# A change to a kernel

A Trainium2 kernel in Tile. Each change is traced through the code before it is run; then its result is given, and at the end why.

## The inputs

From the reference program:

~~~python
kernel_name = 'mk_seq_preln_d2_jaxref_r4_9938b0'
~~~

The reference program's inputs, by name, type and shape:

~~~text
L0_attn_x: float32 [4, 1024, 256]
L0_attn_W_qkv: float32 [256, 768]
L0_attn_W_out: float32 [256, 256]
L0_ffn_gate_w: float32 [256, 8]
L0_ffn_gate_b: float32 [8]
L0_ffn_rw1: float32 [8, 256, 512]
L0_ffn_rb1: float32 [8, 512]
L0_ffn_rw2: float32 [8, 256, 512]
L0_ffn_rb2: float32 [8, 512]
L0_ffn_rw3: float32 [8, 512, 256]
L0_ffn_rb3: float32 [8, 256]
L0_ffn_sw1: float32 [2, 256, 512]
L0_ffn_sb1: float32 [2, 512]
L0_ffn_sw2: float32 [2, 256, 512]
L0_ffn_sb2: float32 [2, 512]
L0_ffn_sw3: float32 [2, 512, 256]
L0_ffn_sb3: float32 [2, 256]
L1_attn_wq: float32 [256, 256]
L1_attn_bq: float32 [256]
L1_attn_wk: float32 [256, 256]
L1_attn_bk: float32 [256]
L1_attn_wv: float32 [256, 256]
L1_attn_bv: float32 [256]
L1_attn_wo: float32 [256, 256]
L1_attn_bo: float32 [256]
L1_attn_gamma: float32 [256]
L1_attn_beta: float32 [256]
L1_ffn_gate_w: float32 [256, 8]
L1_ffn_experts: float32 [8, 256, 256]
~~~

## The kernel

This version passes the check below. Parts that the changes do not touch are left out, as marked.

~~~python
from contextlib import ExitStack
import concourse.bass as bass
import concourse.tile as tile
from concourse import mybir
from concourse._compat import with_exitstack
from concourse.masks import make_identity
F32 = mybir.dt.float32
F32R = mybir.dt.float32r
BF16 = mybir.dt.bfloat16
I32 = mybir.dt.int32
U32 = mybir.dt.uint32
AF = mybir.ActivationFunctionType
ALU = mybir.AluOpType
AX = mybir.AxisListType
PSUM = bass.MemoryType.PSUM
P = 128
D = 256
NB = 4
S = 1024
NT = NB * S // P
UT = 4
UN = UT * P
NU = NT // UT
H = 16
DH = 16
WIN = 64
# ... lines 27 to 29 left out
CAP = S // E
EPS = 1e-5
CLIP = 1e-6
NEG = -1e30
@with_exitstack
def two_layers(
# ... lines 36 to 38 left out
    w_qkv: bass.AP,
# ... lines 40 to 67 left out
):
    nc = tc.nc
    mm = nc.tensor.matmul
    const = ctx.enter_context(tc.tile_pool(name="const", bufs=1))
    small = ctx.enter_context(tc.tile_pool(name="small", bufs=3))
    work = ctx.enter_context(tc.tile_pool(name="work", bufs=3))
    psa = ctx.enter_context(tc.tile_pool(name="psa", bufs=3, space=PSUM))
    psb = ctx.enter_context(tc.tile_pool(name="psb", bufs=1, space=PSUM))
    def two_banks():
        return psa.tile([P, 1024], F32, tag="two", name="two")
    def acc_bank():
        return psb.tile([P, 512], F32, tag="acc", name="acc")
    def misc_bank():
        return psb.tile([P, 512], F32, tag="misc", name="misc")
    def one_bank():
        turns.append(0)
        return acc_bank() if len(turns) % 2 else misc_bank()
# ... lines 85 to 88 left out
    for i in range(NT):
        xt = const.tile([P, D], F32, tag=f"x{i}", name=f"x{i}")
        nc.sync.dma_start(out=xt, in_=x_rows[i * P : (i + 1) * P, :])
        x_t.append(xt)
    ident = const.tile([P, P], F32, tag="ident", name="ident")
    make_identity(nc, ident)
    identb = const.tile([P, P], BF16, tag="identb", name="identb")
    make_identity(nc, identb)
# ... lines 97 to 100 left out
    nc.gpsimd.affine_select(
        out=dsel,
        in_=dsel,
        compare_op=ALU.not_equal,
        fill=1.0,
        base=-DH,
        pattern=[[-32, 4], [0, 32]],
        channel_multiplier=1,
    )
    minus_row = const.tile([P, 1], F32, tag="minus_row", name="minus_row")
    nc.vector.tensor_reduce(minus_row, dsel, AX.X, ALU.max, negate=True)
    def normalise(*args, **kw):
        for _ in normalise_steps(*args, **kw):
            pass
    def normalise_steps(
        u: int, xnT, base: int, keep=None, each=None, into=None, bank=one_bank
    ):
        mv = small.tile([P, UT, 2], F32, tag="mv", name="mv")
        for j in range(UT):
            st = small.tile([P, 6], F32, tag="st", name="st")
            nc.vector.bn_stats(st, x_t[u * UT + j])
            nc.vector.bn_aggr(mv[:, j, :], st)
        std = small.tile([P, UT], F32, tag="std", name="std")
        nc.scalar.activation(std, mv[:, :, 1], AF.Sqrt, bias=eps_t)
        rstd = small.tile([P, UT], F32, tag="rstd", name="rstd")
        nc.vector.reciprocal(rstd, std)
        if keep is not None:
            nc.gpsimd.tensor_copy(keep[:, u * UT : (u + 1) * UT, 0], mv[:, :, 0])
            nc.gpsimd.tensor_copy(keep[:, u * UT : (u + 1) * UT, 1], rstd)
        yield
        for j in range(UT):
            i = u * UT + j
            xn = into(i) if into else work.tile([P, D], F32, tag="xn", name="xn")
            nc.vector.tensor_scalar(
                xn, x_t[i], mv[:, j, 0:1], rstd[:, j : j + 1], ALU.subtract, ALU.mult
            )
            if each is not None:
                each(i, xn)
            tp = bank()
            for kc in range(2):
                nc.tensor.transpose(tp[:, kc * P : (kc + 1) * P], xn[:, kc * P : (kc + 1) * P], ident)
            nc.scalar.copy(
                xnT[:, :, (i - base) * P : (i - base + 1) * P],
                tp[:, : 2 * P].rearrange("p (k t) -> p k t", k=2),
            )
            yield
    with ExitStack() as lc:
        wpool = lc.enter_context(tc.tile_pool(name="a0_w", bufs=1))
        pool = lc.enter_context(tc.tile_pool(name="a0", bufs=2))
        ST = S // P
        WK = WIN + P
        wv_t = wpool.tile([P, 2, D], F32, name="wv0_t")
# ... lines 153 to 221 stand in the diff
                    j = 2 * jp + jj
                    for kc in range(2):
                        mm(
                            ps[:, jj * 512 : jj * 512 + D],
                            lhsT=xnT[:, kc, j * P : (j + 1) * P],
                            rhs=wv_t[:, kc, :],
                            start=(kc == 0),
# ... lines 229 to 235 stand in the diff
                        ps[:, jj * 512 : jj * 512 + D].rearrange("p (h d) -> p h d", d=DH),
                    )
                    vals[u * UT + 2 * jp + jj] = v
                yield
        def products(mask, lo: int, n: int, gp: int, left, l0: int, right, r0: int):
# ... lines 241 to 260 stand in the diff
            return [
                sc.rearrange("p (r c) -> p r c", r=2)[:, :, : 2 * WK].rearrange(
                    "p r (g c) -> p r g c", g=2
# ... lines 264 to 302 stand in the diff
                g = 2 * gp + gg
                for r in range(4):
                    mm(
                        oT_ps[32 * r : 32 * r + 32, g * P : (g + 1) * P],
                        lhsT=vals[i][:, 4 * g + r, :],
                        rhs=pt[:, r, gg, :P],
                        start=True,
                        stop=(before is None),
                        skip_group_check=True,
                    )
                if before is None:
                    continue
                for r in range(4):
                    mm(
                        oT_ps[32 * r : 32 * r + 32, g * P : g * P + WIN],
                        lhsT=vals[i - 1][:, 4 * g + r, :],
                        rhs=before[:, r, gg, P:],
                        start=False,
                        stop=True,
                        skip_group_check=True,
                    )
        def put_out(i: int, oT):
            ps = misc_bank()
            for g in range(4):
                nc.tensor.transpose(ps[:, g * P : (g + 1) * P], oT[:, g * P : (g + 1) * P], ident)
            by_head = ps.rearrange("p (h c) -> p h c", h=H)
            rec = small.tile([P, H, 1], F32, tag="rec0", name="rec0")
            nc.vector.reciprocal(rec[:, :, 0], by_head[:, :, DH])
            c = pool.tile([P, D], F32, tag="ctx", name="ctx0")
            nc.vector.tensor_tensor(
                c.rearrange("p (h d) -> p h d", h=H),
                by_head[:, :, :DH],
                rec.to_broadcast([P, H, DH]),
                ALU.mult,
            )
            yield
            ps = misc_bank()
            for kc in range(2):
                nc.tensor.transpose(ps[:, kc * P : (kc + 1) * P], c[:, kc * P : (kc + 1) * P], ident)
            cT = pool.tile([P, 2, P], F32, tag="cT", name="cT0")
            nc.scalar.copy(cT.rearrange("p k t -> p (k t)"), ps[:, :D])
            yield
            y_ps = misc_bank()
            for kc in range(2):
                mm(y_ps[:, :D], lhsT=cT[:, kc, :], rhs=wo_t[:, kc, :], start=(kc == 0), stop=(kc == 1))
            nc.vector.tensor_tensor(x_t[i], x_t[i], y_ps[:, :D], ALU.add)
        AHEAD = 3
        between = []
        def some(n: int):
            for _ in range(n):
                if between and next(between[0], between) is between:
                    between.pop(0)
        for _ in project(0):
            pass
        between.append(project(1))
        for i in range(AHEAD):
            for gp in range(2):
                maxima(i, gp)
# ... lines 361 to 367 stand in the diff
                        pass
# ... lines 369 to 390 stand in the diff
    with ExitStack() as lc:
        wpool = lc.enter_context(tc.tile_pool(name="f0_w", bufs=1))
        epool = lc.enter_context(tc.tile_pool(name="f0_e", bufs=2))
        pool = lc.enter_context(tc.tile_pool(name="f0", bufs=2))
        xnT = wpool.tile([P, 2, NT * P], F32, name="xnT_f0")
        dram = lc.enter_context(tc.tile_pool(name="f0_d", bufs=1, space=bass.MemoryType.DRAM))
        NE = E + 2
        BT = 2 * P
        NBLK = NT * P * 2 // BT + E - 1
        NSHARE = NT * P // BT
        xs_d = dram.tile([NBLK * BT, D], F32, name="xs_d")
        ys_d = dram.tile([NBLK * BT, D], F32, name="ys_d")
        zeros = wpool.tile([P, 1, D], F32, name="zeros")
        nc.gpsimd.memset(zeros, 0.0)
        xs_fill = xs_d[:, :].rearrange("(p n r) d -> n p r d", p=P, r=13)
        for n in range(NBLK * 2 // 13):
            nc.sync.dma_start(out=xs_fill[n], in_=zeros.to_broadcast([P, 13, D]))
        gw = wpool.tile([P, 2, E], F32, name="gw")
        nc.sync.dma_start(out=gw, in_=gate0_w.rearrange("(k p) e -> p k e", p=P))
        gb = wpool.tile([P, E], F32, name="gb")
        nc.gpsimd.dma_start(out=gb, in_=gate0_b.partition_broadcast(P))
        b3 = wpool.tile([NE, D], F32, name="b3")
        nc.sync.dma_start(out=b3[:E], in_=rb3)
        nc.sync.dma_start(out=b3[E:], in_=sb3)
        bT = []
        for n, (rb, sb) in enumerate(((rb1, sb1), (rb2, sb2))):
            b_raw = wpool.tile([NE, FF], F32, name=f"b_raw{n}")
            nc.sync.dma_start(out=b_raw[:E], in_=rb)
            nc.sync.dma_start(out=b_raw[E:], in_=sb)
            ps = one_bank()
            for f in range(NF):
                nc.tensor.transpose(
                    ps[:, f * 16 : f * 16 + NE], b_raw[:, f * P : (f + 1) * P], ident[:NE, :NE]
                )
            bt = wpool.tile([P, NF, NE], F32, name=f"bT{n}")
            nc.vector.tensor_copy(
                bt, ps[:, : NF * 16].rearrange("p (f e) -> p f e", f=NF)[:, :, :NE]
            )
            bT.append(bt)
        down_i = wpool.tile([P, E], I32, name="down_i")
        nc.gpsimd.iota(down_i, pattern=[[-1, E]], base=E, channel_multiplier=0)
        down = wpool.tile([P, 1, E], F32, name="down")
        nc.vector.tensor_copy(down[:, 0, :], down_i)
        down_b = down.to_broadcast([P, UT, E])
        before_m = wpool.tile([P, P], BF16, name="before_m")
        nc.gpsimd.memset(before_m, 1.0)
        nc.gpsimd.affine_select(
            out=before_m, in_=before_m, compare_op=ALU.is_ge, fill=0.0,
            base=-1, pattern=[[1, P]], channel_multiplier=-1,
        )
        ones_b = wpool.tile([P, P], BF16, name="ones_b")
        nc.gpsimd.memset(ones_b, 1.0)
        full_i = wpool.tile([P, NSHARE], I32, name="full_i")
        nc.gpsimd.iota(full_i, pattern=[[BT, NSHARE]], base=0, channel_multiplier=0)
# ... lines 445 to 447 left out
        nc.gpsimd.iota(blk_i, pattern=[[1, NBLK]], base=0, channel_multiplier=0)
# ... lines 449 to 451 left out
        nc.vector.tensor_scalar(number, down, -1.0, float(E), ALU.mult, ALU.add)
        share = wpool.tile([P, NT, NE], F32, name="share")
        nc.gpsimd.memset(share, 0.5)
        picked = [wpool.tile([P, NT, E], F32, name=f"picked{k}") for k in range(2)]
        weight = [wpool.tile([P, NT, 1], F32, name=f"weight{k}") for k in range(2)]
        marks = wpool.tile([P, NT, E], BF16, name="marks")
        xn_all = []
        def gate(u: int):
            ps = one_bank()
            for j in range(UT):
                i = u * UT + j
                for kc in range(2):
                    mm(
                        ps[:, j * E : (j + 1) * E],
                        lhsT=xnT[:, kc, i * P : (i + 1) * P],
# ... lines 467 to 470 left out
            us = slice(u * UT, (u + 1) * UT)
            def t3(name):
                return small.tile([P, UT, E], F32, tag=name, name=name)
            def t2(name):
                return small.tile([P, UT, 1], F32, tag=name, name=name)
# ... lines 476 to 479 left out
            v.tensor_tensor(
# ... lines 481 to 483 left out
                ALU.add,
            )
            m = t2("m")
            v.tensor_reduce(m[:, :, 0], lg, AX.X, ALU.max)
# ... lines 488 to 491 left out
            v.tensor_reduce(sm[:, :, 0], pr, AX.X, ALU.add)
            rs = t2("rs")
            v.reciprocal(rs, sm)
            v.tensor_tensor(pr, pr, wide(rs), ALU.mult)
            left = pr
            for k in range(2):
                mk = weight[k][:, us]
                v.tensor_reduce(mk[:, :, 0], left, AX.X, ALU.max)
                eq = t3(f"eq{k}")
                v.tensor_tensor(eq, left, wide(mk), ALU.is_equal)
                v.tensor_tensor(eq, eq, down_b, ALU.mult)
                ck = t2(f"ck{k}")
                v.tensor_reduce(ck[:, :, 0], eq, AX.X, ALU.max)
                one = picked[k][:, us]
                v.tensor_tensor(one, eq, wide(ck), ALU.is_equal)
                if k == 0:
                    left = t3("left")
                    v.scalar_tensor_tensor(left, one, -2.0, pr, ALU.mult, ALU.add)
            both = marks[:, us]
            v.tensor_tensor(both, picked[0][:, us], picked[1][:, us], ALU.add)
            v.tensor_tensor(share[:, us, :E], both, pr, ALU.mult)
            ps = one_bank()
            for j in range(UT):
                nc.tensor.transpose(
                    ps[:NE, j * P : (j + 1) * P], share[:, u * UT + j, :], ident
                )
            shT = pool.tile([NE, UN], F32, tag="act", name="shT", bufs=3)
            nc.scalar.copy(shT, ps[:NE, :])
            for j in range(UT):
                ps = one_bank()
                mm(ps[:, :D], lhsT=shT[:, j * P : (j + 1) * P], rhs=b3, start=True, stop=True)
                xt = x_t[u * UT + j]
                v.tensor_tensor(xt, xt, ps[:, :D], ALU.add)
        def kept_rows(i: int):
            xn_all.append(wpool.tile([P, D], F32, name=f"xn_kept{i}"))
# ... lines 527 to 535 left out
        def shared(e: int, weights, u: int):
            w1_t, w2_t, w3_t = weights
            cols = slice(u * UN, (u + 1) * UN)
            glu = pool.tile([P, NF, UN], F32, tag="glu", name="glu")
            for f in range(NF):
                ps = two_banks()
                for n, w_t in enumerate((w1_t, w2_t)):
                    for kc in range(2):
                        mm(
                            ps[:, n * 512 : (n + 1) * 512],
                            lhsT=w_t[:, kc, f * P : (f + 1) * P],
                            rhs=xnT[:, kc, cols],
# ... lines 548 to 550 left out
                act = pool.tile([P, UN], F32, tag="act", name="act", bufs=3)
                nc.scalar.activation(act, ps[:, :512], AF.Silu, bias=bT[0][:, f, e : e + 1])
                nc.vector.scalar_tensor_tensor(
                    glu[:, f, :], ps[:, 512:], bT[1][:, f, e : e + 1], act, ALU.add, ALU.mult
                )
            for jp in range(UT // 2):
                ps = one_bank()
                for jj in range(2):
                    j = 2 * jp + jj
                    for f in range(NF):
                        mm(
# ... lines 562 to 567 left out
                for jj in range(2):
                    i = u * UT + 2 * jp + jj
                    nc.vector.scalar_tensor_tensor(
# ... lines 571 to 574 left out
                        ALU.mult,
                        ALU.add,
                    )
        first = load_expert(sw1[0], sw2[0], sw3[0])
        for u in range(NU):
            normalise(u, xnT, 0, into=kept_rows)
# ... lines 581 to 583 left out
        ps = one_bank()
        pos_ps = ps[:, : (NT + 1) * E].rearrange("p (i e) -> p i e", e=E)
        mm(
            pos_ps[:, :NT, :], lhsT=before_m, rhs=marks, start=True, stop=False,
            skip_group_check=True,
        )
        for i in range(NT):
            mm(
                pos_ps[:, i + 1 :, :],
                lhsT=ones_b,
                rhs=marks[:, i : i + 1, :].to_broadcast([P, NT - i, E]),
                start=False,
                stop=(i == NT - 1),
                skip_group_check=True,
            )
        pos = wpool.tile([P, NT + 1, E], F32, name="pos")
# ... lines 600 to 602 left out
        v.tensor_tensor(
            over,
            pos[:, NT, :].unsqueeze(2).to_broadcast([P, E, NSHARE]),
# ... lines 606 to 609 left out
        v.tensor_reduce(blocks, over, AX.X, ALU.add)
        ends = blocks
        for step in (1, 2, 4):
            sums = wpool.tile([P, E], F32, name=f"ends{step}")
            v.tensor_copy(sums[:, :step], ends[:, :step])
            v.tensor_tensor(sums[:, step:], ends[:, step:], ends[:, :-step], ALU.add)
            ends = sums
        begins = wpool.tile([P, 1, E], F32, name="begins")
        v.tensor_tensor(begins[:, 0, :], ends, blocks, ALU.subtract)
        v.tensor_scalar(begins, begins, float(BT), None, ALU.mult)
        v.tensor_tensor(
            pos[:, :NT, :], pos[:, :NT, :], begins.to_broadcast([P, NT, E]), ALU.add
        )
        slots = []
        for k in range(2):
            v.tensor_tensor(picked[k], picked[k], pos[:, :NT, :], ALU.mult)
            slot_f = wpool.tile([P, NT], F32, name=f"slot_f{k}")
            v.tensor_reduce(slot_f, picked[k], AX.X, ALU.add)
            slot = wpool.tile([P, NT], I32, name=f"slot{k}")
            v.tensor_copy(slot, slot_f)
            slots.append(slot)
# ... lines 631 to 638 left out
        v.tensor_reduce(owner[:, :, 0], past, AX.X, ALU.add)
# ... lines 640 to 649 left out
        for n in range(2):
            bb = wpool.tile([P, NF, NBLK], F32, name=f"b_blk{n}")
            for f in range(NF):
                by_e = pool.tile([P, NBLK, E], F32, tag="by_e", name="by_e", bufs=1)
                v.tensor_tensor(
                    by_e, past, bT[n][:, f : f + 1, :E].to_broadcast([P, NBLK, E]), ALU.mult
                )
                v.tensor_reduce(bb[:, f, :], by_e, AX.X, ALU.add)
            b_blk.append(bb)
        for i in range(NT):
# ... lines 660 to 673 left out
        for n in range(NBLK):
# ... lines 675 to 678 left out
            xb = pool.tile([P, 2, D], F32, tag="xb", name="xb", bufs=2)
# ... lines 680 to 683 left out
            for kc in range(2):
                for a in range(2):
                    nc.tensor.transpose(
                        ps[:, (2 * kc + a) * P : (2 * kc + a + 1) * P],
                        xb[:, a, kc * P : (kc + 1) * P],
                        ident,
                    )
            xbT = pool.tile([P, 2, BT], F32, tag="xbT", name="xbT")
            nc.scalar.copy(xbT.rearrange("p k t -> p (k t)"), ps)
            glu = pool.tile([P, NF, BT], F32, tag="glu", name="glu_b")
            for fp in range(NF // 2):
                ps = two_banks()
                for m, w_t in enumerate((w1_t, w2_t)):
                    for ff in range(2):
                        f = 2 * fp + ff
                        for kc in range(2):
                            mm(
                                ps[:, (2 * m + ff) * BT : (2 * m + ff + 1) * BT],
                                lhsT=w_t[:, kc, f * P : (f + 1) * P],
# ... lines 703 to 706 left out
                for ff in range(2):
                    f = 2 * fp + ff
                    act = pool.tile([P, BT], F32, tag="act", name="act_b", bufs=3)
# ... lines 710 to 712 left out
                    nc.vector.scalar_tensor_tensor(
# ... lines 714 to 717 left out
                        ALU.add,
                        ALU.mult,
                    )
            ps = one_bank()
            for a in range(2):
                for f in range(NF):
                    mm(
# ... lines 725 to 738 left out
        for i in range(NT):
            for k in range(2):
                yr = pool.tile([P, D], F32, tag="yr0", name="yr0", bufs=3)
# ... lines 742 to 747 left out
                nc.vector.scalar_tensor_tensor(
                    x_t[i], yr, weight[k][:, i, :], x_t[i], ALU.mult, ALU.add
                )
    with ExitStack() as lc:
        wpool = lc.enter_context(tc.tile_pool(name="a1_w", bufs=1))
        pool = lc.enter_context(tc.tile_pool(name="a1", bufs=2))
        dram = lc.enter_context(tc.tile_pool(name="a1_d", bufs=2, space=bass.MemoryType.DRAM))
        HN = S // H
        HU = UN // HN
        NP = NT
# ... lines 758 to 761 left out
        wqk_t = []
        for n, w in enumerate((wq, wk)):
            w_raw = wpool.tile([P, 2, D], F32, name=f"w1_raw{n}")
            nc.sync.dma_start(out=w_raw, in_=w.rearrange("(k p) e -> p k e", p=P))
            w_t = wpool.tile([P, 2, D], F32, name=f"w1_t{n}")
            nc.vector.tensor_scalar(
                w_t.rearrange("p k (d c) -> p k d c", c=H),
                w_raw.rearrange("p k (c d) -> p k d c", d=DH),
                1.0 if n else DH**-0.5, None, ALU.mult,
            )
            wqk_t.append(w_t)
# ... lines 773 to 775 left out
        for n, b in enumerate((bq, bk)):
            nc.sync.dma_start(
                out=b_raw[2 * n : 2 * n + 2].rearrange("g (d c) -> g d c", c=H),
                in_=b.rearrange("(c g d) -> g d c", g=2, c=H),
            )
        ps = one_bank()
        nc.tensor.transpose(ps[:, :4], b_raw, ident[:4, :4])
        b_col = wpool.tile([P, 4], F32, name="b1_col")
        nc.vector.tensor_copy(b_col, ps[:, :4])
        nc.vector.tensor_scalar(b_col[:, :2], b_col[:, :2], DH**-0.5, None, ALU.mult)
        bv_b = wpool.tile([P, 1, 8, DH], F32, name="bv_b")
        for c2 in range(2):
            nc.gpsimd.dma_start(
                out=bv_b[64 * c2 : 64 * c2 + 64, 0],
                in_=bv.rearrange("(k c d) -> c k d", c=2, d=DH)[c2].partition_broadcast(64),
            )
        rows_b = []
        for n, a in enumerate((gamma, beta, bo)):
            t = wpool.tile([P, D], F32, name=f"rows_b{n}")
            nc.gpsimd.dma_start(out=t, in_=a.partition_broadcast(P))
            rows_b.append(t)
        gamma_b, beta_b, bo_b = rows_b
        stats = wpool.tile([P, NT, 2], F32, name="stats")
        HR = 4 * DH
        q_ring, k_ring = [], []
        for n in range(RING):
            q_ring.append(wpool.tile([P, S], F32R, name=f"q_st{n}"))
            k_ring.append(wpool.tile([P, S], F32R, name=f"k_st{n}"))
        top_ring = []
        for n in range(2):
            st = wpool.tile([P, S], F32R, name=f"top_st{n}")
            nc.gpsimd.memset(st.bitcast(F32), 0.0)
            top_ring.append(st)
# ... lines 809 to 812 left out
        halves, vals = {}, {}
        def project(u: int):
            xnT = pool.tile([P, 2, UN], F32, tag="xnT", name="xnT_a1")
            yield from normalise_steps(u, xnT, u * UT, keep=stats, bank=misc_bank)
            for n, w_t in enumerate(wqk_t):
                ps = two_banks()
                for g in range(2):
                    for kc in range(2):
                        mm(
                            ps[:, g * UN : (g + 1) * UN],
                            lhsT=w_t[:, kc, g * P : (g + 1) * P],
                            rhs=xnT[:, kc, :],
# ... lines 825 to 827 left out
                split = pool.tile([P, 2, 2, UN], F32R, tag="split", name="split")
                for g in range(2):
                    bias = b_col[:, 2 * n + g : 2 * n + g + 1]
                    src = ps[:, g * UN : (g + 1) * UN]
                    nc.scalar.activation(split[:, 0, g, :], src, AF.Identity, bias=bias)
                    nc.vector.scalar_tensor_tensor(
                        split[:, 1, g, :], src, bias, split[:, 0, g, :].bitcast(F32),
                        ALU.add, ALU.subtract,
                    )
                d = dram.tile([HU, 2, DH, H, HN], F32, tag=f"halves{n}", name=f"halves{n}")
                for half in range(2):
                    for g in range(2):
                        nc.sync.dma_start(
                            out=d[:, half].rearrange("h (g d) c t -> g (d c) h t", g=2)[g],
                            in_=split[:, half, g].bitcast(F32).rearrange("p (h t) -> p h t", t=HN),
                        )
                halves[u, n] = d
                yield
            v_t = pool.tile([P, HU, 8, 32], F32, tag="v_t", name="v_t", bufs=3)
            nc.gpsimd.memset(v_t.rearrange("p h k c -> p (h k) c")[:, :, DH:], 1.0)
            for hq in range(HU // 4):
                ps = misc_bank()
                for hh in range(4):
                    t0 = (4 * hq + hh) * HN
                    for c2 in range(2):
                        for kc in range(2):
                            mm(
                                ps[64 * c2 : 64 * c2 + 64, hh * P : (hh + 1) * P],
                                lhsT=xnT[:, kc, t0 : t0 + HN],
                                rhs=wv_t[:, kc].rearrange("p (k c d) -> p c k d", c=2, d=DH)[:, c2],
# ... lines 858 to 860 left out
                nc.vector.tensor_tensor(
                    v_t[:, 4 * hq : 4 * hq + 4, :, :DH],
                    ps.rearrange("p (h k d) -> p h k d", k=8, d=DH),
                    bv_b.to_broadcast([P, 4, 8, DH]),
                    ALU.add,
                )
                yield
            vals[u] = v_t
        def load(p: int):
            u, i = divmod(p, UT)
            q_st, k_st = q_ring[p % RING].bitcast(F32), k_ring[p % RING].bitcast(F32)
            for hh in range(2):
# ... lines 873 to 875 left out
                for m in range(2):
                    row = HR * hh + 2 * DH * m
                    nc.sync.dma_start(out=q_st[row : row + 2 * DH], in_=q_d)
                    for row in (row, row + DH):
                        nc.sync.dma_start(
                            out=k_st[row : row + DH], in_=k_d[DH * m : DH * m + DH]
                        )
        def maxima(p: int, j: int, kk: int, tops):
            q_st, k_st = q_ring[p % RING], k_ring[p % RING]
            sc = two_banks().rearrange("p (h c) -> p h c", h=2)
            for hh in range(2):
                rows = slice(HR * hh, HR * hh + HR)
                mm(
                    sc[:, hh],
                    lhsT=q_st[rows, j * P : (j + 1) * P],
                    rhs=k_st[rows, kk * 512 : (kk + 1) * 512],
# ... lines 892 to 894 left out
            nc.vector.tensor_reduce(tops[:, :, j, kk], sc, AX.X, ALU.max)
        def max_rows(p: int, tops):
            top = small.tile([P, 2 * 8], F32, tag="top", name="top")
            nc.vector.tensor_reduce(
                top, tops.rearrange("p h j k -> p (h j) k"), AX.X, ALU.max
            )
            ps = misc_bank()
            nc.tensor.transpose(ps[:16, :P], top, ident)
            split = pool.tile([16, 2, P], F32R, tag="top_split", name="top_split")
            nc.scalar.copy(split[:, 0, :], ps[:16, :P])
# ... lines 905 to 907 left out
            d = dram.tile([2, 2, S], F32, tag="tops_d", name="tops_d", bufs=3)
# ... lines 909 to 917 left out
        def scores(p: int, k: int, rp: int):
            q_st, k_st = q_ring[p % RING], k_ring[p % RING]
            sc = two_banks()
            cols = slice(rp * 512, (rp + 1) * 512)
            for top in range(2):
                for hh in range(2):
                    rows = slice(HR * hh, HR * hh + HR)
                    mm(
                        sc[:, hh * 512 : (hh + 1) * 512],
                        lhsT=minus[rows] if top else k_st[rows, k * P : (k + 1) * P],
                        rhs=(top_ring[p % 2] if top else q_st)[rows, cols],
# ... lines 929 to 931 left out
            pt = pool.tile([P, 1024], F32, tag="pT", name="pT", bufs=6)
            nc.scalar.activation(pt, sc, AF.Exp)
            return pt
        def sums(p: int, k: int, hh: int, pts, oT_ps):
            n = 2 * p + hh
            for r in range(4):
                mm(
                    oT_ps[32 * r : 32 * r + 32, hh * D : (hh + 1) * D],
                    lhsT=vals[n // HU][:, n % HU, k, :],
                    rhs=pts[r // 2][:, hh * 512 + (r % 2) * D : hh * 512 + (r % 2 + 1) * D],
                    start=(k == 0 and hh == 0),
                    stop=(k == 7),
                    skip_group_check=True,
                )
        ys = []
        def put_out(i: int, oT):
            ps = misc_bank()
            for g in range(4):
                nc.tensor.transpose(
                    ps[:, g * P : (g + 1) * P], oT[:, g].rearrange("p h n -> p (h n)"), ident
                )
            by_chunk = ps.rearrange("p (g r c) -> p r g c", g=4, r=4)
            rec = small.tile([P, 4, 4, 1], F32, tag="rec1", name="rec1")
            nc.vector.reciprocal(rec[:, :, :, 0], by_chunk[:, :, :, DH])
            c = pool.tile([P, D], F32, tag="ctx", name="ctx")
            nc.vector.tensor_tensor(
                c.rearrange("p (r g d) -> p r g d", r=4, g=4),
                by_chunk[:, :, :, :DH],
                rec.to_broadcast([P, 4, 4, DH]),
                ALU.mult,
            )
            yield
            ps = misc_bank()
            for kc in range(2):
                nc.tensor.transpose(ps[:, kc * P : (kc + 1) * P], c[:, kc * P : (kc + 1) * P], ident)
            cT = pool.tile([P, 2, P], F32, tag="cT", name="cT")
            nc.scalar.copy(cT.rearrange("p k t -> p (k t)"), ps[:, :D])
            yield
            y_ps = misc_bank()
            for kc in range(2):
                mm(y_ps[:, :D], lhsT=cT[:, kc, :], rhs=wo_t[:, kc, :], start=(kc == 0), stop=(kc == 1))
            y = pool.tile([P, D], F32, tag="y", name="y", bufs=YT + 1)
            nc.vector.tensor_scalar(
                y, x_t[i], stats[:, i, 0:1], stats[:, i, 1:2], ALU.subtract, ALU.mult
            )
            nc.gpsimd.tensor_tensor(y, y, bo_b, ALU.add)
            nc.vector.tensor_tensor(y, y, y_ps[:, :D], ALU.add)
            ys.append(y)
            yield
            if len(ys) < YT:
                return
            mv = small.tile([P, YT, 2], F32, tag="mv1", name="mv1")
            for j in range(YT):
                st = small.tile([P, 6], F32, tag="st", name="st")
                nc.vector.bn_stats(st, ys[j])
                nc.vector.bn_aggr(mv[:, j, :], st)
            std = small.tile([P, YT], F32, tag="std1", name="std1")
            nc.scalar.activation(std, mv[:, :, 1], AF.Sqrt, bias=eps_t)
            rstd = small.tile([P, YT], F32, tag="rstd1", name="rstd1")
            nc.vector.reciprocal(rstd, std)
            yield
            for j in range(YT):
                x = x_t[i + 1 - YT + j]
                nc.vector.tensor_scalar(
                    ys[j], ys[j], mv[:, j, 0:1], rstd[:, j : j + 1], ALU.subtract, ALU.mult
                )
                nc.gpsimd.tensor_tensor(ys[j], ys[j], gamma_b, ALU.mult)
                nc.gpsimd.tensor_tensor(ys[j], ys[j], beta_b, ALU.add)
                nc.gpsimd.tensor_tensor(x, x, ys[j], ALU.add)
            ys.clear()
        AHEAD = 12
        KT = 8
        between = []
        def some():
            if between and next(between[0], between) is between:
                between.pop(0)
        top_parts = {}
        def maxima_step(m: int, kk: int):
# ... lines 1010 to 1012 left out
            if j == 0 and kk == 0:
                top_parts[p] = small.tile([P, 2, KT, 2], F32, tag="tops", name="tops")
            maxima(p, j, kk, top_parts[p])
            if j == KT - 1 and kk == 1:
                max_rows(p, top_parts.pop(p))
        for _ in project(0):
            pass
        between.append(project(1))
        for p in range(3):
            load(p)
        for m in range(AHEAD):
            for kk in range(2):
                maxima_step(m, kk)
        before, oT_ps = None, None
        for s in range(NP * KT + 1):
            p, k = divmod(s, KT)
            if k == 0:
                if p % UT == 1:
                    for job in between:
                        for _ in job:
                            pass
                    between.clear()
                if p + 3 < NP:
                    load(p + 3)
                if p % UT == 3 and p + 5 < NP:
                    between.append(project(p // UT + 2))
            if k == 1:
                oT_ps = acc_bank()
            pts = []
            for half in range(2):
                if p < NP:
                    pts.append(scores(p, k, half))
                    maxima_step(s + AHEAD, half)
                if s:
                    sums(*divmod(s - 1, KT), half, before, oT_ps)
                some()
            before = pts
            if k == 0 and s:
                oT = work.tile([P, 4, 2, HN], F32, tag="oT", name="oT1", bufs=2)
                nc.scalar.copy(
                    oT.rearrange("p g h n -> p h g n"),
# ... lines 1054 to 1056 left out
        for job in between:
            for _ in job:
                pass
    with ExitStack() as lc:
        wpool = lc.enter_context(tc.tile_pool(name="f1_w", bufs=1))
# ... lines 1062 to 1072 left out
        nc.gpsimd.iota(place_i, pattern=[[1, S]], base=0, channel_multiplier=0)
# ... lines 1074 to 1076 left out
        nc.gpsimd.iota(slot_i, pattern=[[0, BE]], base=1, channel_multiplier=1)
# ... lines 1078 to 1083 left out
        nc.gpsimd.iota(number_i, pattern=[[1, E]], base=0, channel_multiplier=0)
# ... lines 1085 to 1093 left out
        for u in range(NU):
            xnT = pool.tile([P, 2, UN], F32, tag="xnT", name="xnT_f1")
# ... lines 1096 to 1140 left out
        ps = two_banks()
# ... lines 1142 to 1159 left out
        ps = one_bank()
# ... lines 1161 to 1202 left out
        ps = one_bank()
# ... lines 1204 to 1251 left out
def kernel(**inputs):
# ... lines 1253 to 1259 left out
    for name in _INS:
        a = _np.ascontiguousarray(inputs[name])
        arrays[f"in_{name}_dram"] = a
        args.append(nc.dram_tensor(f"in_{name}_dram", a.shape, _mybir.dt.from_np(a.dtype), kind="ExternalInput").ap())
    for i, (shape, dtype) in enumerate(_OUTS):
        dt = _mybir.dt.from_np(_np.dtype(dtype))
        args.append(nc.dram_tensor(f"out_{i}_dram", shape, dt, kind="ExternalOutput").ap())
# ... lines 1267 to 1271 left out
~~~

## The check

Each version is built for the chip and then run in the instruction-level simulator with its race detector on. The run must end, and the outputs must be finite and agree with the reference within bounds. A version can fail by a data race, a semaphore race, a deadlock, NaN or inf, wrong values, a read of memory that it has not written, or a refusal by the build. The simulator fills memory that was never written with NaN and refuses most reads of bytes that still belong to an earlier tile. Tile gives a tile its slot at its first write; tiles of one tag take their slots in the order in which the code first writes them, while other ready work may be reordered; a deadlock over slots is found when the kernel is built.

## Change 1, to the kernel above

~~~diff
--- before.py
+++ after.py
@@ -153,69 +153,90 @@
         nc.scalar.dma_start(
             out=wv_t, in_=w_qkv[:, 2 * D :].rearrange("(k p) e -> p k e", p=P)
         )
-        wqk_pad = []
+        wqk_t = []
         with tc.tile_pool(name="a0_raw", bufs=1) as rpool:
-            w_raw = rpool.tile([P, 2, 2 * D], F32, name="w_raw")
-            nc.scalar.dma_start(
-                out=w_raw, in_=w_qkv[:, : 2 * D].rearrange("(k p) e -> p k e", p=P)
-            )
             for n in range(2):
-                pad = wpool.tile([P, 2, 4, P], F32, name=f"wqk_pad{n}")
-                nc.gpsimd.memset(pad, 0.0)
-                nc.gpsimd.tensor_copy(
-                    pad.rearrange("p k g (r c) -> p k (g r) c", c=32)[:, :, :, :DH],
-                    w_raw[:, :, n * D : (n + 1) * D].rearrange("p k (h d) -> p k h d", d=DH),
-                )
-                wqk_pad.append(pad)
+                w_raw = rpool.tile([P, 2, D], F32, name=f"w_raw{n}")
+                nc.scalar.dma_start(
+                    out=w_raw,
+                    in_=w_qkv[:, n * D : (n + 1) * D].rearrange("(k p) e -> p k e", p=P),
+                )
+                w_t = wpool.tile([P, 2, D], F32, name=f"wqk_t{n}")
+                for kc in range(2):
+                    for j in range(2):
+                        half = slice(j * P, (j + 1) * P)
+                        (nc.vector if j else nc.gpsimd).tensor_copy(
+                            w_t[:, kc, half].rearrange("p (r g d) -> p g r d", r=4, d=DH),
+                            w_raw[:, kc, half].rearrange("p (g r d) -> p g r d", r=4, d=DH),
+                        )
+                wqk_t.append(w_t)
         wo_t = wpool.tile([P, 2, D], F32, name="wo0_t")
         nc.scalar.dma_start(out=wo_t, in_=w_out.rearrange("(k p) e -> p k e", p=P))
         mask_q = wpool.tile([P, 2, WK], BF16, name="mask_q")
-        mask_k = wpool.tile([P, 2, WK], BF16, name="mask_k")
-        for mask, lo in ((mask_q, -1), (mask_k, 0)):
-            nc.gpsimd.memset(mask, 0.0)
-            nc.gpsimd.affine_select(
-                out=mask, in_=mask, compare_op=ALU.is_ge, fill=NEG,
-                base=lo, pattern=[[0, 2], [1, WK]], channel_multiplier=-1,
-            )
-            nc.gpsimd.affine_select(
-                out=mask, in_=mask, compare_op=ALU.is_ge, fill=NEG,
-                base=WIN - 1 - lo, pattern=[[0, 2], [-1, WK]], channel_multiplier=1,
-            )
-        top_pad = []
-        for n in range(3):
-            tp = wpool.tile([P, 4, 4, 32], F32, name=f"top_pad{n}")
-            nc.gpsimd.memset(tp, 0.0)
-            top_pad.append(tp)
-        qTs, kTs, vals = {}, {}, {}
+        nc.gpsimd.memset(mask_q, 0.0)
+        nc.gpsimd.affine_select(
+            out=mask_q, in_=mask_q, compare_op=ALU.is_ge, fill=NEG,
+            base=-1, pattern=[[0, 2], [1, WK]], channel_multiplier=-1,
+        )
+        nc.gpsimd.affine_select(
+            out=mask_q, in_=mask_q, compare_op=ALU.is_ge, fill=NEG,
+            base=WIN, pattern=[[0, 2], [-1, WK]], channel_multiplier=1,
+        )
+        low_rows = wpool.tile([P, 1], F32, name="low_rows")
+        spread = wpool.tile([P, P], F32, name="spread")
+        nc.gpsimd.memset(spread, 0.0)
+        nc.gpsimd.affine_select(
+            out=spread.rearrange("p (r c) -> p r c", r=4)[:, :, :DH],
+            in_=spread.rearrange("p (r c) -> p r c", r=4)[:, :, :DH],
+            compare_op=ALU.not_equal, fill=1.0,
+            base=0, pattern=[[-32, 4], [-1, DH]], channel_multiplier=1,
+        )
+        nc.vector.tensor_reduce(low_rows, spread, AX.X, ALU.max)
+        q_buf, k_buf = [], []
+        for n in range(2):
+            q = wpool.tile([P, 4, S], F32, name=f"qT{n}")
+            nc.gpsimd.memset(q[:, 1::2], 0.0)
+            q_buf.append(q)
+            k = wpool.tile([P, 4, S], F32, name=f"kT{n}")
+            nc.gpsimd.memset(k[:, 1::2], 0.0)
+            nc.vector.tensor_scalar(k[:, 1::2], k[:, 1::2], minus_row, None, ALU.add)
+            k_buf.append(k)
+        vals = {}
         def project(u: int):
             b, uu = divmod(u, S // UN)
             xnT = pool.tile([P, 2, UN], F32, tag="xnT", name="xnT_a0")
             yield from normalise_steps(u, xnT, u * UT, bank=misc_bank)
-            if uu == 0:
-                qTs[b] = pool.tile([P, 4, S], F32, tag="qT", name="qT")
-                kTs[b] = pool.tile([P, 4, S], F32, tag="kT", name="kT")
             cols = slice(uu * UN, (uu + 1) * UN)
-            for gp in range(2):
-                for n in range(2):
-                    ps = two_banks()
-                    for gg in range(2):
-                        for kc in range(2):
-                            mm(
-                                ps[:, gg * 512 : (gg + 1) * 512],
-                                lhsT=wqk_pad[n][:, kc, 2 * gp + gg, :],
-                                rhs=xnT[:, kc, :],
-                                start=(kc == 0),
-                                stop=(kc == 1),
-                            )
-                    src = ps.rearrange("p (g t) -> p g t", g=2)
-                    gs = slice(2 * gp, 2 * gp + 2)
-                    if n:
-                        nc.vector.tensor_scalar(
-                            kTs[b][:, gs, cols], src, minus_row, None, ALU.add
+            q, k = q_buf[b % 2], k_buf[b % 2]
+            for n in range(2):
+                ps = two_banks()
+                for j in range(2):
+                    for kc in range(2):
+                        mm(
+                            ps[:, j * 512 : (j + 1) * 512],
+                            lhsT=wqk_t[n][:, kc, j * P : (j + 1) * P],
+                            rhs=xnT[:, kc, :],
+                            start=(kc == 0),
+                            stop=(kc == 1),
                         )
-                    else:
-                        nc.scalar.activation(qTs[b][:, gs, cols], src, AF.Copy, scale=DH**-0.5)
-                    yield
+                    if j == 0:
+                        yield
+                src = ps.rearrange("p (j t) -> p j t", j=2)
+                if n:
+                    nc.vector.tensor_scalar(
+                        k[:, ::2, cols], src, low_rows, minus_row, ALU.mult, ALU.add
+                    )
+                    high = pool.tile([P, 2, UN], F32, tag="high", name="high")
+                    nc.scalar.copy(high, src)
+                else:
+                    nc.scalar.activation(q[:, ::2, cols], src, AF.Copy, scale=DH**-0.5)
+                    high = q[:, ::2, cols]
+                for r in range(4):
+                    nc.sync.dma_start(
+                        out=(k if n else q)[32 * r : 32 * r + DH, 1::2, cols],
+                        in_=high[32 * r + DH : 32 * r + 32],
+                    )
+                yield
             for jp in range(UT // 2):
                 ps = two_banks()
                 for jj in range(2):
@@ -229,7 +250,7 @@
                             stop=(kc == 1),
                         )
                 for jj in range(2):
-                    v = pool.tile([P, H, 32], F32, tag="v0", name="v0", bufs=9)
+                    v = pool.tile([P, H, 32], F32, tag="v0", name="v0", bufs=11)
                     nc.gpsimd.memset(v[:, :, DH:], 1.0)
                     nc.vector.tensor_copy(
                         v[:, :, :DH],
@@ -241,20 +262,21 @@
             scs = [two_banks(), two_banks()]
             banks = [scs[r // 2][:, (r % 2) * 512 : (r % 2) * 512 + 2 * WK] for r in range(4)]
             parts = [bk.rearrange("p (g c) -> p g c", g=2)[:, :, lo : lo + n] for bk in banks]
-            for part in parts:
-                mm(
-                    part, lhsT=identb, rhs=mask[:, :, lo : lo + n], start=True, stop=False,
-                    skip_group_check=True,
-                )
+            if mask is not None:
+                for part in parts:
+                    mm(
+                        part, lhsT=identb, rhs=mask[:, :, lo : lo + n], start=True, stop=False,
+                        skip_group_check=True,
+                    )
+            rows = 32 if mask is None else DH
             for gg in range(2):
+                g = 2 * gp + gg
                 for r in range(4):
-                    rows = slice(32 * r, 32 * r + 32)
-                    g = 2 * gp + gg
                     mm(
                         parts[r][:, gg, :],
-                        lhsT=left[rows, g, l0 : l0 + P],
-                        rhs=right[rows, g, r0 : r0 + n],
-                        start=False,
+                        lhsT=left[32 * r : 32 * r + rows, g, l0 : l0 + P],
+                        rhs=right[32 * r : 32 * r + rows, g, r0 : r0 + n],
+                        start=(mask is None and gg == 0),
                         stop=(gg == 1),
                         skip_group_check=True,
                     )
@@ -264,39 +286,45 @@
                 )[:, :, :, lo : lo + n]
                 for sc in scs
             ]
+        tops = {}
         def maxima(i: int, gp: int):
             b, t = divmod(i, ST)
             lo = 0 if t else WIN
-            scs = products(
-                mask_q, lo, WK - lo, gp, qTs[b], t * P, kTs[b], t * P - WIN + lo
-            )
+            q, k = q_buf[b % 2], k_buf[b % 2]
+            scs = products(mask_q, lo, WK - lo, gp, q, t * P, k, t * P - WIN + lo)
+            if gp == 0:
+                tops[i] = small.tile([P, 4, 4], F32, tag="top0", name="top0")
             for ab in range(2):
                 nc.vector.tensor_reduce(
-                    top_pad[i % 3][
-                        :, 2 * gp : 2 * gp + 2, 2 * ab : 2 * ab + 2, DH
-                    ].rearrange("p g r -> p r g"),
-                    scs[ab],
-                    AX.X,
-                    ALU.max,
+                    tops[i][:, 2 * ab : 2 * ab + 2, 2 * gp : 2 * gp + 2], scs[ab], AX.X, ALU.max
                 )
         def put_maxima(i: int):
             b, t = divmod(i, ST)
-            topT = misc_bank()
-            for g in range(4):
-                nc.tensor.transpose(
-                    topT[:, g * P : (g + 1) * P],
-                    top_pad[i % 3][:, g].rearrange("p r c -> p (r c)"),
-                    ident,
-                )
-            q = qTs[b][:, :, t * P : (t + 1) * P]
-            nc.vector.tensor_tensor(q, q, topT.rearrange("p (g q) -> p g q", g=4), ALU.add)
+            ps = misc_bank()
+            nc.tensor.transpose(ps[:H, :P], tops.pop(i).rearrange("p r g -> p (r g)"), ident)
+            topT = small.tile([H, P], F32, tag="topT", name="topT")
+            nc.vector.tensor_copy(topT, ps[:H, :P])
+            for r in range(4):
+                nc.sync.dma_start(
+                    out=q_buf[b % 2][32 * r + DH : 32 * r + DH + 1, :, t * P : (t + 1) * P],
+                    in_=topT[4 * r : 4 * r + 4, :],
+                )
         def weigh(i: int, gp: int):
             b, t = divmod(i, ST)
             n = WK if t < ST - 1 else P
-            scs = products(mask_k, 0, n, gp, kTs[b], t * P, qTs[b], t * P)
-            pt = pool.tile([P, 4, 2, WK], F32, tag=f"pT{gp}", name=f"pT{gp}")
+            scs = products(None, 0, n, gp, k_buf[b % 2], t * P, q_buf[b % 2], t * P)
+            pt = pool.tile([P, 4, 2, WK], F32, tag=f"pT{gp}", name=f"pT{gp}", bufs=3)
             for ab in range(2):
                 nc.scalar.activation(pt[:, 2 * ab : 2 * ab + 2, :, :n], scs[ab], AF.Exp)
+            heads = pt.rearrange("p r g c -> p (r g) c")
+            nc.gpsimd.affine_select(
+                out=heads[:, :, :P], in_=heads[:, :, :P], compare_op=ALU.is_ge, fill=0.0,
+                base=0, pattern=[[0, 8], [1, P]], channel_multiplier=-1,
+            )
+            nc.gpsimd.affine_select(
+                out=heads[:, :, WIN:n], in_=heads[:, :, WIN:n], compare_op=ALU.is_ge, fill=0.0,
+                base=-1, pattern=[[0, 8], [-1, n - WIN]], channel_multiplier=1,
+            )
             return pt
         def sums(i: int, gp: int, pt, before, oT_ps):
             for gg in range(2):
@@ -361,7 +389,7 @@
                 some(1)
             put_maxima(i)
         pts = {}
-        for i in range(NT):
+        for i in range(NT + 1):
             if i % UT == 1:
                 for job in between:
                     for _ in job:
@@ -369,22 +397,28 @@
                 between.clear()
                 if i // UT + 2 < NU:
                     between.append(project(i // UT + 2))
-            oT_ps = acc_bank()
-            m = i + AHEAD
+            m, last = i + AHEAD, i - 1
+            if i:
+                oT_ps = acc_bank()
             for gp in range(2):
-                pts[i, gp] = weigh(i, gp)
+                if i < NT:
+                    pts[i, gp] = weigh(i, gp)
+                if i:
+                    sums(
+                        last, gp, pts[last, gp],
+                        pts.get((last - 1, gp)) if last % ST else None, oT_ps,
+                    )
+                some(1)
                 if m < NT:
                     maxima(m, gp)
-                some(1)
-                if gp:
-                    sums(i, 0, pts[i, 0], pts.get((i - 1, 0)) if i % ST else None, oT_ps)
+                    some(2 - gp)
             if m < NT:
                 put_maxima(m)
-            some(1)
-            sums(i, 1, pts[i, 1], pts.get((i - 1, 1)) if i % ST else None, oT_ps)
-            oT = work.tile([P, 512], F32, tag="oT", name="oT0", bufs=2)
-            nc.scalar.copy(oT, oT_ps)
-            between.insert(0, put_out(i, oT))
+                some(1)
+            if i:
+                oT = work.tile([P, 512], F32, tag="oT", name="oT0", bufs=2)
+                nc.scalar.copy(oT, oT_ps)
+                between.insert(0, put_out(last, oT))
         for job in between:
             for _ in job:
                 pass
~~~

### Trace

1. The diff, hunk by hunk.
 - Weights: `wqk_pad` becomes compact `wqk_t`, copied head-permuted on gpsimd and vector. `mask_k` and `top_pad` go. `low_rows`, `spread` and static `q_buf`/`k_buf` [P,4,S] ×2 arrive.
 - `project`: one `two_banks()` per n with a `yield` after j == 0. DMAs move the odd heads, and there is a new tag `high`.
 - `v0` bufs go from 9 to 11.
 - `products`: the mask is optional, rows are 16 or 32, and `start` is conditional.
 - `maxima`/`put_maxima`: `top0`, one transpose, `topT`, four row DMAs.
 - `weigh`: pT bufs=3, and two `affine_select` after the Exp.
 - Main loop: NT+1 trips, `sums` one trip late, and a new count of `some` steps.

2. Head layout. `"p (r g d) -> p g r d"` puts head 4(2j+g')+r at column 32r+16g'+d of half j. PSUM half j then holds group 2j in rows 32r..+15 and group 2j+1 in rows 32r+16..+31. `q[:, ::2, cols]` takes groups 0 and 2, and the DMA moves the high rows to `1::2`. This matches the head 4g+r used by `vals[i][:, 4 * g + r, :]`.

3. Do junk rows of even groups reach the scores? `maxima` reads 16 rows only. `weigh` reads 32. There k is `low_rows*src + minus_row`, which is 0 in rows 17..31 and -1 in row 16. Odd k groups were memset to 0 and had `minus_row` added, so they agree. Row 16 of q is overwritten with the maximum by `put_maxima`, after the `high` DMA has read it in traced order. The product is q·k − top, as intended.

4. Maxima order. `top0` is [P, r, g], so its transpose has row 4r+g. `topT[4r:4r+4]` gives the four groups for partition 32r+16. Output shape is [1,4,128] and input [4,128], 512 elements each. The Trainium skill does not say whether the builder wants equal shapes, so some doubt stays here.

5. Masks after Exp. The first keeps c−p ≥ 0. The second keeps −1−c'+p ≥ 0 with c = 64+c', so c−p ≤ 63. Both equal the old `mask_k`. Columns below 64 cannot break the upper bound, and columns from 128 cannot break the lower.

6. PSUM bits in `weigh`. gg=0 has `start=True` and clears its bank; gg=1 with `start=False` finds clear bits and overwrites, as the Trainium skill's PSUM page states for TensorE. Each r has its own bank, so different row tiles do not share one.

7. pT with 3 slots. At trip i, `weigh(i)` is written while trip i still reads i−1 and i−2. That is three live tiles. pT of i−3 was last read on trip i−1. Enough.

8. v0 with 11 slots. `project` takes 5 steps of normalising, 4 for q/k, then v pairs at steps 10 and 11. On trip 1 six `some` steps reach step 6. On trip 2 three go to `put_out` and three to steps 7..9. On trip 3 steps 10 and 11 write v8..v11. v11 needs v0's slot, last read by `sums(1)` on trip 2. Enough.

9. Is a "two" slot held over the new yield harmful? At the end of trip 1, project(2) pauses after step 6 holding one of three slots. Trip 2 runs `weigh`, `maxima`, `weigh`, each with two tiles, before it resumes. Slots come from a free pool, so the other two serve each pair in turn. No cycle follows.

10. q/k reuse: project(4) begins on trip 9, when `weigh` has finished batch 0 and `maxima` is at 12. project(4) has finished by the flush at trip 13, where m=16. The order is sound.

11. Space: a0 comes to about 155008 bytes (q/k 65536, pT 36864, v0 22528, xnT and high 16384, the rest small). With x tiles and constants about 34 KB, work 7168, visible small tags about 6 KB and `a0_raw` 4096, it stays some 6 KB below 208 KiB. Hidden tags prevent an exact sum.

12. Tail of the loop. `put_out` needs three `next` calls: c; then cT and its copy; then `y_ps` and the add. cT is written in call 2 and read in call 3. Tag `cT` has the pool default of 2 slots. The old loop made three `some(1)` calls on every trip, just enough. The new one has `some(1)` per gp unconditionally, but `some(2 - gp)` and the last `some(1)` sit under `if m < NT`. Does the tail fall behind?
 NT = 32, so m ≥ 32 from i = 29, and trips 29..32 give only two steps each.
 - i=29: 29 % 4 == 1 flushes put_out(27). No new project (9 < 8 is false). Steps meet an empty list. put_out(28) is inserted.
 - i=30: two steps on 28 write cT28, whose reader is pending. 29 is inserted in front.
 - i=31: two steps on 29 write cT29, pending. 30 is inserted in front; the list is [30, 29, 28].
 - i=32: 32 % 4 == 0, no flush. Two steps on 30 want to write cT30.

13. Which slot can cT30 get? Slots are held by cT28 and cT29, whose readers `mm(y_ps[:, :D], lhsT=cT[:, kc, :] ...)` are emitted only in the final `for job in between`, after put_out(31) and put_out(30).
 Could the reader of cT28 be moved ahead? It writes `y_ps = misc_bank()`, tag "misc" with one slot, and tiles of one tag are first written in code order. The misc tile before cT30's copy is the transposed c of put_out(30), and it is freed only when `nc.scalar.copy(cT..., ps[:, :D])` reads it. That copy waits for a cT slot. So cT30's copy waits for y28 or y29, they wait for the misc bank, and the bank waits for cT30's copy. The cycle is closed on every schedule.

14. The other rings at the tail: oT (2 slots) and ctx (2 slots) are read in calls 1 and 2, before the third tile of their tag is written. They do not stall. Only cT does.

15. Weighing: layout, masks, PSUM bits and the pT and v0 rings all hold. The DMA shape pair in step 4 and possible exp overflow on unmasked scores are only possible faults. The cT/misc cycle at i=32 is certain from printed lines and should be found when the kernel is built. The forecast is a deadlock over slots.

Verdict before the run: it deadlocks (chance of passing: 4 in 100).

### Result

The version deadlocked.

~~~text
DeadlockException: Deadlock detected!
Tile mv_5343 (needed by I-5346, InstBNStatsAggregate from kernel.py::122) is waiting for a slot of tag 'mv' (without tag= or offset=, a tile's tag is its name) of pool 'small' (bufs=3); all of that tag's slots are held by mv_4881, mv_5035, mv_5189.
Tile st_5353 (needed by I-5354, InstBNStats from kernel.py::121) is waiting for a slot of tag 'st' (without tag= or offset=, a tile's tag is its name) of pool 'small' (bufs=3); all of that tag's slots are held by st_5344, st_5347, st_5350.
Tile cT0_4764 (needed by I-4765, InstTensorCopy from kernel.py::371) is waiting for a slot of tag 'cT' of pool 'a0' (bufs=2); all of that tag's slots are held by cT0_4636, cT0_4715.
Tile misc_4768 (needed by I-4769, InstMatmult from kernel.py::355) is waiting for a slot of tag 'misc' (without tag= or offset=, a tile's tag is its name) of pool 'psb' (bufs=1); all of that tag's slots are held by misc_4761.
If the tiles on a line above must be live at the same time, raise bufs= for their tag or give some of them another tag.
  line 1301, in kernel: with _tile.TileContext(nc) as tc:
~~~

## Why change 1 failed

Another version passed the same check. Against the failing version (the hunks that bear on the fault; one other is left out):

~~~diff
--- before.py
+++ after.py
@@ -375,11 +372,12 @@
                 mm(y_ps[:, :D], lhsT=cT[:, kc, :], rhs=wo_t[:, kc, :], start=(kc == 0), stop=(kc == 1))
             nc.vector.tensor_tensor(x_t[i], x_t[i], y_ps[:, :D], ALU.add)
         AHEAD = 3
-        between = []
+        outs, between = [], []
         def some(n: int):
             for _ in range(n):
-                if between and next(between[0], between) is between:
-                    between.pop(0)
+                jobs = outs or between
+                if jobs and next(jobs[0], jobs) is jobs:
+                    jobs.pop(0)
         for _ in project(0):
             pass
         between.append(project(1))
@@ -411,15 +409,15 @@
                 some(1)
                 if m < NT:
                     maxima(m, gp)
-                    some(2 - gp)
+                some(2 - gp)
             if m < NT:
                 put_maxima(m)
-                some(1)
+            some(1)
             if i:
                 oT = work.tile([P, 512], F32, tag="oT", name="oT0", bufs=2)
                 nc.scalar.copy(oT, oT_ps)
-                between.insert(0, put_out(last, oT))
-        for job in between:
+                outs.append(put_out(last, oT))
+        for job in outs:
             for _ in job:
                 pass
     with ExitStack() as lc:
~~~

`put_out` needs three `next` calls: the second copies into `cT`, the third reads it. The change put `some(2 - gp)` and the last `some(1)` under `if m < NT`. With NT = 32 and AHEAD = 3, trips 29 to 32 therefore make two calls each.

Trip 29 flushes the list and later inserts `put_out(28)`. Trips 30, 31 and 32 each take the newest job, put at the front by `between.insert(0, ...)`, as far as its `cT` copy. `cT0_4636` and `cT0_4715` (tiles 28 and 29, likely) fill both slots, and `cT0_4764` waits. Its source `misc_4761` holds the only misc bank. `misc_4768`, likely the first transpose of `put_out(31)`, waits behind it, and every `y_ps` that would free a `cT` comes later still in the same tag. The `mv` and `st` lines are the next phase's normalisation, likely queued behind.

The deciding rule is the stated one: tiles of one tag are first written in code order. The message confirms the held slots. Making both `some` calls unconditional gives six calls per trip at the tail, so each `put_out` finishes before the next begins. The `outs` list drains the oldest job first. This cures the cycle. The earlier passing loop made three unconditional `some(1)` calls per trip.

On a chip. The build stops while the instructions are being ordered, so no program exists and nothing reaches a chip.

The trace in hindsight. Steps 12 and 13 decided it: two calls per trip against three needed, then the `cT`/misc cycle. The message names the same tags and the same count of held tiles.

Step 1 is false in "DMAs move the odd heads": `1::2` selects groups 1 and 3, which are heads 4 to 7 and 12 to 15.

The printed hunks of the other version leave `put_maxima`, the `[4, 128]` row DMAs and the late masking as they were, and that version passes. Unless the left-out hunk changes them, that settles step 4's shape doubt for the builder and step 15's overflow doubt for the check's inputs. Step 9 is borne out by the failing build: it got past every paused `two` tile of `project` to trip 32, and its message names no wait on that tag. Step 11's sum rested partly on left-out tags.

To carry over. When a change makes the calls that drain interleaved generators conditional, count the calls per trip over the last trips against the `next` calls that each job needs, one more than its yields. Then compare the half-finished jobs with the slots of every tag they keep across a yield, following the single-slot bank in code order.
